# A change to a kernel

A Trainium2 kernel in raw Bass. Each change is traced through the code before it is run; then its result is given, and at the end why.

## The inputs

From the reference program:

~~~python
kernel_name = 'mk_vit_tower_cls_d1_tok_img1024_r4_669928'
~~~

The reference program's inputs, by name, type and shape:

~~~text
x: float32 [32, 256, 256, 1]
cls_tok: float32 [1, 1, 256]
L0_tok_Wa: float32 [1024, 1]
L0_tok_ba: float32 [1]
L0_tok_Wd1: float32 [3072, 3]
L0_tok_bd1: float32 [3]
L0_tok_Wd2: float32 [12288, 3]
L0_tok_bd2: float32 [3]
L0_tok_Wd3: float32 [49152, 3]
L0_tok_bd3: float32 [3]
L0_attn_R: float32 [256, 256]
L0_ffn_gate_w: float32 [8, 256]
L0_ffn_ln_gamma: float32 [256]
L0_ffn_ln_beta: float32 [256]
L0_ffn_fc1s: float32 [8, 1024, 256]
L0_ffn_b1s: float32 [8, 1024]
L0_ffn_fc2s: float32 [8, 256, 1024]
L0_ffn_b2s: float32 [8, 256]
~~~

## The kernel

This version passes the check below. Parts that the changes do not touch are left out, as marked.

~~~python
from contextlib import ExitStack
import concourse.bass as bass
from concourse import mybir
ALU = mybir.AluOpType
ACT = mybir.ActivationFunctionType
AX_X = mybir.AxisListType.X
F32 = mybir.dt.float32
F32R = mybir.dt.float32r
BF16 = mybir.dt.bfloat16
F16 = mybir.dt.float16
I32 = mybir.dt.int32
P = 128
NB = 32
NH = 2
D = 256
NT = 257
NE = 8
NF = 1024
KTOK = NB * NT // NE
NJ = 10
CG = 8
DG = D + NE
LEAF = 4
SLOTS = [P] * 8 + [KTOK - 8 * P]
CHUNKS = [(0, 3), (3, 6), (6, 9)]
TAIL_W = sum(SLOTS[6:])
EPS = 1e-5
MASKED = -1.0e9
PARTS = ((0, 0), (0, 1), (1, 0))
TESTS = 13
BITS = 26
CONST = {}
# ... lines 33 to 38 left out
NCONST = _at
def build_program(nc, x, cls_tok, Wa, ba, Wd1, bd1, Wd2, bd2, Wd3, bd3, R, gate_w, gate_wT, gamma, beta,
                  fc1T, b1, fc2T, b2, b2T, const, out, debug=None):
    ctx = ExitStack()
    with ctx:
        def sb(name, shape, dt=F32):
            return ctx.enter_context(nc.sbuf_tensor(name, shape, dt))
        def sem(name):
            return ctx.enter_context(nc.semaphore(name))
        rows = nc.dram_tensor("rows", [NB * NT, DG], F32).ap()
        out_rows = out.rearrange("b t d -> (b t) d")
        bank = [ctx.enter_context(nc.psum_tensor(f"bank{i}", [P, 512], F32)) for i in range(8)]
        Zb, Hb, Tb, Rb, Sb, Pb, Ab0, Ab1 = bank
        Ab = [Ab0, Ab1]
        Lb = [bank[0], bank[1], bank[6]]
        RB = [{1: [bank[3 * h + k][:, 0:384] for k in range(3)], 3: [bank[3 * h + k][:, 384:480] for k in range(3)],
               2: [bank[6][:, 0:192], bank[6][:, 192:384], bank[7][:, 0:192]]} for h in range(NH)]
        RA = [bank[3 * h][:, 480:512] for h in range(NH)]
        C = sb("C", [P, NCONST])
        def cst(name):
            return C[:, CONST[name][0]:CONST[name][1]]
        ident = cst("ident")
        identb = sb("identb", [P, P], BF16)
        causalb = sb("causalb", [P, P], BF16)
        Rw = sb("Rw", [P, 2, D])
        gwT = sb("gwT", [P, 2, NE])
        gam = sb("gam", [P, 2])
        bet = sb("bet", [P, 2])
        b1s = sb("b1s", [P, NE, 8])
        b2c = sb("b2c", [P, NE, 2])
        bandb = sb("bandb", [NB, NJ])
        mhalf = sb("mhalf", [P, 6])
        GL = sb("GL", [P, NB, NH, NE])
        GM = sb("GM", [P, NB, NH, NE])
        sd0 = sb("sd0", [P, NB, NH])
        dm = sb("dm", [P, NB, NH])
        GV = sb("GV", [P, NH, 2, 4, NB])
        V = sb("V", [P, 2, NT])
        ge = sb("ge", [P, 2, NT])
        eq = sb("eq", [P, 2, NT])
        sc = sb("sc", [P, 2, NT])
        one = sb("one", [P, NT])
        Tv = sb("Tv", [P, 2])
        Tc = sb("Tc", [P, 2])
        Tn = sb("Tn", [P, 2])
        Tp = sb("Tp", [P, 2])
        bit = sb("bit", [P, 2])
        cnt = sb("cnt", [P, 2], F16)
        sameh = sb("sameh", [P, P], F16)
        mm2 = sb("mm2", [P, 2])
        cgt = sb("cgt", [P, 2])
        need = sb("need", [P, 2])
        tot = sb("tot", [P, 2])
        beg = sb("beg", [P, 2])
        fin = sb("fin", [P, 2])
        begM = sb("begM", [P, 5, 2])
        finM = sb("finM", [P, 5, 2])
        TB = sb("TB", [P, 2, NT + 3], BF16)
        iot = sb("iot", [P, KTOK])
        ohu = sb("ohu", [P, KTOK], BF16)
        oh = sb("oh", [P, KTOK], BF16)
        SM = sb("SM", [P, 9, 3])
        rk = sb("rk", [P, 9])
        pos = sb("pos", [P, 9])
        jk = sb("jk", [P, NT], BF16)
        rowf = sb("rowf", [P, 9])
        idx = [sb(f"idx{i}", [P, 9], I32) for i in range(2)]
        sidx = [sb(f"sidx{i}", [P, 9], I32) for i in range(2)]
        b2b = [sb(f"b2b{i}", [P, D]) for i in range(2)]
        ot = [sb(f"ot{i}", [P, D]) for i in range(2)]
        bn0 = sb("bn0", [P, NH, 6])
        bn1 = sb("bn1", [P, NH, 6])
        sg = sb("sg", [P, NE])
        vcls = sb("vcls", [P, NE])
        cbs = sb("cbs", [P, D])
        cyp = sb("cyp", [P, D])
        phase = ExitStack()
        def sb(name, shape, dt=F32):
            return phase.enter_context(nc.sbuf_tensor(name, shape, dt))
        BIG = sb("BIG", [P, NB * NH * D])
        XS = BIG[:, :].rearrange("p (h g b c) -> p h g b c", h=NH, b=NB, c=CG)
        ARENA = sb("ARENA", [P, 10816])
        a = [0]
        def cut(n):
            a[0] += n
            assert a[0] <= 10816, a[0]
            return ARENA[:, a[0] - n:a[0]]
        WP = cut(NH * D * NJ).rearrange("p (h c j) -> p h c j", h=NH, c=D)
        bsum = [{lv: cut((D >> lv) * 3) for lv in (1, 2, 3)} for _ in range(NH)]
        band = {lv: cut(3 * (D >> lv) * 3).rearrange("p (k m) -> p k m", k=3) for lv in (1, 2, 3)}
        bandA = cut(32)
        Xc = [cut(NH * D).rearrange("p (h c) -> p h c", h=NH) for _ in range(2)]
        L1 = cut(NH * 128).rearrange("p (h c) -> p h c", h=NH)
        L2 = cut(NH * 64).rearrange("p (h c) -> p h c", h=NH)
        late, a[0] = a[0], 0
        Zw = cut(NH * D).rearrange("p (h c) -> p h c", h=NH)
        I2 = cut(NH * 64).rearrange("p (h c) -> p h c", h=NH)
        I1 = cut(NH * 128).rearrange("p (h c) -> p h c", h=NH)
        Q = [cut(NH * D).rearrange("p (h c) -> p h c", h=NH) for _ in range(2)]
        Ex = [cut(NH * DG).rearrange("p (h c) -> p h c", h=NH) for _ in range(4)]
        ERT = [cut(2 * D).rearrange("p (c t) -> p c t", c=2) for _ in range(2)]
        PTS = [cut(384) for _ in range(2)]
        U = [cut(NH * DG).rearrange("p (h c) -> p h c", h=NH) for _ in range(2)]
        assert a[0] <= late - 2 * NH * D - NH * 192
        a[0] = late
        Pr = [cut(388) for _ in range(2)]
        hc = [sb(f"hc{i}", [P, NH, D]) for i in range(4)]
        gwb = sb("gwb", [P, NE, D])
        clsb = sb("clsb", [P, D])
        ET = [sb(f"ET{i}", [P, 2, NT]) for i in range(2)]
        H1 = [sb(f"H1{i}", [P, NH, D]) for i in range(2)]
        Bs = [sb(f"Bs{i}", [P, NH, D]) for i in range(2)]
        Yp = [sb(f"Yp{i}", [P, NH, D]) for i in range(2)]
        ST = [sb(f"ST{i}", [P, 16]) for i in range(2)]
        A6 = sb("A6", [P, 6])
        N6 = [sb(f"N6{i}", [P, 6]) for i in range(2)]
        O1 = [sb(f"O1{i}", [P, 2]) for i in range(2)]
        nmx = [sb(f"nmx{i}", [P, 2]) for i in range(2)]
        rsm = [sb(f"rsm{i}", [P, 2]) for i in range(2)]
        W8 = sb("W8", [P, NB, 8])
        TUG = sb("TUG", [P, NB, NH, NE])
        TEG = sb("TEG", [P, NB, NH, NE])
        TST = sb("TST", [P, NB + 4, 16])
        LM = sb("LM", [CG * NJ, NB, CG])
        lgr = sb("lgr", [CG * NJ, NB])
        zz = sb("zz", [NB, NJ])
        z2 = sb("z2", [NB, NJ])
        bw = sb("bw", [NB, NJ])
        mx3 = sb("mx3", [NB, 3])
        bwT = sb("bwT", [NJ, NB])
        CX = sb("CX", [P, DG])
        ch = sb("ch", [P, DG])
        junk = sb("junk", [P, D])
        cst8 = sb("cst8", [P, 24])
        cbn = sb("cbn", [P, 6])
        cpw = sb("cpw", [P, 4])
        cgl = sb("cgl", [P, NE])
        phase.close()
        WH = [[ctx.enter_context(nc.sbuf_tensor(f"w{l}{'hl'[i]}{eh}", [P, k, n], F32R)) for i in range(2)]
              for l, k, n in ((1, 2, NF), (2, 8, D)) for eh in range(2)]
        w1s, w2s = WH[0:2], WH[2:4]
        hT = [[ctx.enter_context(nc.sbuf_tensor(f"h{'hl'[i]}{p}", [P, 8, 384], F32R)) for i in range(2)]
              for p in range(2)]
        yT = [None, None]
        yT[0] = ctx.enter_context(nc.sbuf_tensor("yh", [P, 2, 384], F32R))
        raw = ctx.enter_context(nc.sbuf_tensor("raw", [P, 2 * NF], F32))
        yT[1] = ctx.enter_context(nc.sbuf_tensor("yl", [P, 2, 384], F32R))
        yr = ctx.enter_context(nc.sbuf_tensor("yr", [P, 2, 384], F32))
        oT = ctx.enter_context(nc.sbuf_tensor("oT", [P, 2, TAIL_W], F32))
        hr = [ctx.enter_context(nc.sbuf_tensor(f"hr{i}", [P, 384], F32)) for i in range(2)]
        ob = [ctx.enter_context(nc.sbuf_tensor(f"ob{i}", [P, D], F32)) for i in range(3)]
        yg = [ctx.enter_context(nc.sbuf_tensor(f"yg{i}", [P, 9, DG], F32)) for i in range(2)]
        names = """ld_const ld_x0 ld_x1 ld_x2 ld_x3 ld_par ld_band0 ld_band1 ld_band2 ld_band3 ld_bias ld_cls cvt wp wp_part wp_v rep lg_mm lg_m lg_r z_mm z_c z_e bw_t bw_c w8_mm w8
            cls_d cls_p cls_a cls_t et0 cls_st cls_g zero
            xc xc_l z_done zw inv q h0 st0_b st0 var pow nrm hcE et et_ev er er_ev eg eg_ev sm nmax pexp pt pt_ev av u h1 rv
            st1_b st1 tug teg base yp tab base_st0 base_st1 yp_st0 yp_st1
            gt_c gt_t gt_v vt_st vsp_t vsp thr tc cn tk_c tk_mm
            ohd smm smc ixc ixd wld bld0 bld1 whi wlo hhi hlo yhi yr gat00 gat01 gat02 gat10 gat11 gat12 yt_t yt hmm hact om oadd omul omt oev obk scat0 scat1 scat2 idc""".split()
        s = {n: sem(n) for n in names}
        def after(eng, name, count):
            if not isinstance(count, int) or count > 0:
                eng.wait_ge(s[name], count)
        def apart(eng):
            eng.nop(nofuse=True)
        LAG = 4
        UNROLL = 4
        class Step:
            def __init__(self, i, k):
                self.n, self.p, self.r = i * UNROLL + k, k % 2, k % 4
                self.h = i * (UNROLL // 2) + k // 2
        HEAD, TAIL = 4, 28
        def steps(eng, emit):
            def images(i, k, bounded):
                return [Step(i, k)] + [Step(i, k + d) if not bounded or 0 <= k + d < NB else None
                                       for d in range(1, -LAG - 1, -1)]
            for k in range(HEAD):
                emit(*images(0, k, True))
            with eng.Fori(HEAD // UNROLL, TAIL // UNROLL) as i:
                for k in range(UNROLL):
                    emit(*images(i, k, False))
            for k in range(TAIL, NB + LAG):
                emit(*images(0, k, True))
        class Job:
            def __init__(self, el, k):
                self.el, self.eh, self.c = el + k // 6, k // 3 % 2, k % 3
                self.q, self.j, self.p = self.el * 2 + self.eh, el * 6 + k, k % 2
                self.e = self.el + 4 * self.eh
                self.q_next = not (isinstance(self.q, int) and self.q == NE - 1)
                self.t0, self.t1 = CHUNKS[self.c]
                self.w = sum(SLOTS[self.t0:self.t1])
        def place_bank(job, t):
            return bank[6 + t % 2] if isinstance(job.q, int) and job.q == 0 else bank[7]
        def early(prev, tiles):
            return tiles[:max(0, len(tiles) - 3)] if prev else tiles
        def spread(tiles, at, steps_):
            return [tile for i, tile in enumerate(tiles) if (i + 1) * steps_ // (len(tiles) + 1) == at]
        def back_bank(t):
            return bank[4 + t % 2][:, 0:D] if t < 8 else bank[4][:, D:2 * D]
        def jobs(eng, emit):
            def one(el, k):
                if isinstance(el, int) and el == 0 and k < 3:
                    both = [(3, t) for t in range(9)] + [(6, t) for t in range(9)]
                    tiles = both[(0, 5, 11)[k]:(5, 11, 18)[k]]
                else:
                    far = k // 3 * 3 + 6
                    tiles = [(far, t) for t in range(*((0, 2), (2, 5), (5, 9))[k % 3])]
                last = isinstance(el, int) and el == 3
                emit(Job(el, k - 1) if k or not isinstance(el, int) or el else None, Job(el, k),
                     Job(el, k + 1) if not last or k < 5 else None,
                     [(Job(el, f), t) for f, t in tiles if not last])
            for k in range(6):
                one(0, k)
            with eng.Fori(1, 3) as el:
                for k in range(6):
                    one(el, k)
            for k in range(6):
                one(3, k)
            emit(Job(3, 5), None, None, [])
        block = ctx.enter_context(nc.Block())
        @block.sync
        def _(sp):
            sp.dma_start(C[:, :], const).then_inc(s["ld_const"], 16)
            for lv, W in ((1, Wd3), (3, Wd1), (2, Wd2)):
                rows_ = D >> lv
                sp.dma_start(band[lv][0:rows_, :, :], W.rearrange("(k y x) j -> y k (x j)", k=3, y=rows_))\
                    .then_inc(s[f"ld_band{lv}"], 16)
            sp.dma_start(bandA[0:32, :], Wa.rearrange("(y x) j -> y (x j)", y=32)).then_inc(s["ld_band0"], 16)
            n = NB * NH * D // 4
            for q in range(4):
                sp.dma_start(BIG[:, q * n:(q + 1) * n], x[:, q * n:(q + 1) * n]).then_inc(s[f"ld_x{q}"], 16)
                if q == 0:
                    sp.dma_start(clsb[:, :], cls_tok.rearrange("a b d -> (a b) d").partition_broadcast(P)
                                 .rearrange("p a d -> p (a d)")).then_inc(s["ld_cls"], 16)
                    sp.dma_start(gwb[:, :, :], gate_w.unsqueeze(0).partition_broadcast(P)
                                 .rearrange("p a e d -> p (a e) d")).then_inc(s["ld_cls"], 16)
            sp.dma_start(Rw[:, :, :], R.rearrange("(c p) e -> p c e", p=P)).then_inc(s["ld_par"], 16)
            sp.dma_start(gwT[:, :, :], gate_wT).then_inc(s["ld_par"], 16)
            sp.dma_start(gam[:, :], gamma).then_inc(s["ld_par"], 16)
            sp.dma_start(bet[:, :], beta).then_inc(s["ld_par"], 16)
            sp.dma_start(b1s[:, :, :], b1).then_inc(s["ld_par"], 16)
            sp.dma_start(b2c[:, :, :], b2T).then_inc(s["ld_par"], 16)
            after(sp, "cls_g", 1)
            cls_out = out.rearrange("b t d -> b (t d)")[:, 0:D]
            cls_rows = rows.rearrange("(b t) d -> b (t d)", b=NB)
            sp.dma_start(cls_out, cbs[0:NB, :]).then_inc(s["cls_st"], 16)
            sp.dma_start(cls_rows[:, 0:D], cyp[0:NB, :]).then_inc(s["cls_st"], 16)
            sp.dma_start(cls_rows[:, D:DG], vcls[0:NB, :]).then_inc(s["cls_st"], 16)
            out_img = out.rearrange("b t d -> b (t d)")
            rows_img = rows.rearrange("(b t) d -> b (t d)", b=NB)
            def emit(_t, _nxt, _a, _b, _c, _d, m):
                if m:
                    dst = out_img[bass.ds(m.n, 1), D:].rearrange("b (h p d) -> p (b h) d", h=NH, p=P)
                    sp.wait_ge(s["base"], m.n + 1)
                    sp.dma_start(dst, Bs[m.p][:, :, :]).then_inc(s[f"base_st{m.p}"], 16)
                    dst = rows_img[bass.ds(m.n, 1), DG:].rearrange("b (h p d) -> p (b h) d", h=NH, p=P)[:, :, 0:D]
                    sp.wait_ge(s["yp"], m.n + 1)
                    sp.dma_start(dst, Yp[m.p][:, :, :]).then_inc(s[f"yp_st{m.p}"], 16)
            steps(sp, emit)
            def weights(el, eh, layer):
                q, e = el * 2 + eh, el + 4 * eh
                after(sp, "wlo", q * 2 + layer)
                if layer == 0:
                    sp.dma_start(raw[:, :], fc1T[bass.ds(e, 1), :, :].rearrange("e p c -> p (e c)"))\
                        .then_inc(s["wld"], 16)
                else:
                    sp.dma_start(raw[:, :], fc2T[bass.ds(e, 1), :, :].rearrange("e p c -> p (e c)"))\
                        .then_inc(s["wld"], 16)
                    after(sp, "oadd", (q - 1) * 6)
                    sp.dma_start(b2b[eh][:, :], b2[bass.ds(e, 1), :].partition_broadcast(P).rearrange("p e d -> p (e d)"))\
                        .then_inc(s[f"bld{eh}"], 16)
            sp.wait_ge(s["cls_g"], 1)
            weights(0, 0, 0)
            vt = rows_img[:, DG:].rearrange("b (h p e) -> p b h e", h=NH, p=P)[:, :, :, D:DG]
            sp.wait_ge(s["gt_v"], 2)
            for h in range(NH):
                sp.dma_start(vt[:, :, h, :], GL[:, :, h, :]).then_inc(s["vt_st"], 16)
            weights(0, 0, 1)
            weights(0, 1, 0)
            weights(0, 1, 1)
            with sp.Fori(1, 4) as el:
                for eh in range(2):
                    for layer in range(2):
                        weights(el, eh, layer)
            for r in range(3):
                sp.wait_ge(s[f"scat{r}"], 16 * 3 * NE)
        @block.gpsimd
        def _(po):
            g = nc.gpsimd
            g.memset(mhalf[:, :], -0.5).then_inc(s["zero"], 1)
            g.iota(iot[:, :], [[1, KTOK]], base=0, channel_multiplier=0, allow_small_or_imprecise_dtypes=True)\
                .then_inc(s["zero"], 1)
            po.wait_ge(s["cls_d"], 1)
            po.wait_ge(s["zero"], 1)
            g.tensor_tensor(cst8[:, 3:4], cst8[:, 2:3], mhalf[:, 0:1], ALU.pow).then_inc(s["cls_p"], 1)
            po.wait_ge(s["cls_d"], 2)
            g.tensor_tensor(cpw[:, 2:4], cpw[:, 0:2], mhalf[:, 0:2], ALU.pow).then_inc(s["cls_p"], 1)
            def columns(m):
                after(po, "xc", m.n)
                after(po, "z_done", m.n - 1)
                xv = XS[:, :, :, bass.ds(m.n, 1), :].rearrange("p h g b c -> p h g (b c)")
                x0, x1 = xv[:, :, :, 0::2], xv[:, :, :, 1::2]
                dst = Xc[m.p]
                g.tensor_tensor(L1.rearrange("p h (g c) -> p h g c", c=CG // 2), x0, x1, ALU.add).then_inc(s["xc_l"], 1)
                g.tensor_tensor(dst[:, :, 128:256].rearrange("p h (g c) -> p h g c", c=CG // 2), x0, x1, ALU.subtract)
                po.wait_ge(s["xc_l"], m.n * 2 + 1)
                g.tensor_tensor(L2[:, :, :], L1[:, :, 0::2], L1[:, :, 1::2], ALU.add).then_inc(s["xc_l"], 1)
                g.tensor_tensor(dst[:, :, 64:128], L1[:, :, 0::2], L1[:, :, 1::2], ALU.subtract)
                po.wait_ge(s["xc_l"], m.n * 2 + 2)
                g.tensor_tensor(dst[:, :, 0:32], L2[:, :, 0::2], L2[:, :, 1::2], ALU.add)
                g.tensor_tensor(dst[:, :, 32:64], L2[:, :, 0::2], L2[:, :, 1::2], ALU.subtract).then_inc(s["xc"], 1)
            def emit(t, nxt, _a, b, _c, _d, m):
                if b:
                    after(po, "hcE", b.n - 1)
                po.wait_ge(s["var"], t.n + 1)
                g.tensor_tensor(ST[t.p][:, 8:14], A6[:, :], mhalf[:, :], ALU.pow).then_inc(s["pow"], 1)
                if nxt:
                    columns(nxt)
                po.wait_ge(s["pow"], t.n + 1)
                g.tensor_copy(TST[:, bass.ds(t.n, 1), :].rearrange("p b k -> p (b k)"), ST[t.p][:, :])\
                    .then_inc(s["tab"], 1)
            for q in range(4):
                po.wait_ge(s[f"ld_x{q}"], 16)
            columns(Step(0, 0))
            steps(po, emit)
            def low(eh, q, layer):
                hi, lo = (w1s, w2s)[layer][eh]
                po.wait_ge(s["whi"], q * 2 + layer + 1)
                g.tensor_tensor(lo[:, :, :].rearrange("p a b -> p (a b)"), raw[:, :],
                                hi[:, :, :].rearrange("p a b -> p (a b)"), ALU.subtract).then_inc(s["wlo"], 1)
            low(0, 0, 0)
            low(0, 0, 1)
            tok = bass.IndirectOffsetOnAxis
            def gather(job):
                eh = job.eh
                for t, m in enumerate(SLOTS):
                    po.wait_ge(s["ixd"], job.q * 9 + t + 1)
                    apart(po)
                    g.indirect_dma_start(out=yg[eh][0:m, t, :], out_offset=None, in_=rows,
                                         in_offset=tok(ap=idx[eh][0:m, t:t + 1], axis=0))\
                        .then_inc(s[f"gat{eh}{t // 3}"], 16)
                if not isinstance(job.q, int) or job.q > 1:
                    for r in range(3):
                        po.wait_ge(s[f"scat{r}"], (job.q - 1) * 48)
                apart(po)
                g.tensor_copy(sidx[eh][:, 0:8], idx[eh][:, 0:8])
                g.tensor_copy(sidx[eh][0:SLOTS[8], 8:9], idx[eh][0:SLOTS[8], 8:9]).then_inc(s["idc"], 1)
            def scatter(job):
                for t in range(job.t0, job.t1):
                    m = SLOTS[t]
                    po.wait_ge(s["omul"], job.q * 9 + t + 1)
                    if t == 0:
                        po.wait_ge(s["idc"], job.q + 1)
                        for r in range(3):
                            after(po, f"scat{r}", job.q * 48)
                    apart(po)
                    g.indirect_dma_start(out=out_rows, out_offset=tok(ap=sidx[job.eh][0:m, t:t + 1], axis=0),
                                         in_=ob[t % 3][0:m, :], in_offset=None, compute_op=ALU.add)\
                        .then_inc(s[f"scat{t % 3}"], 16)
            po.wait_ge(s["cls_st"], 48)
            for q in range(2):
                po.wait_ge(s[f"base_st{q}"], 16 * NB // 2)
                po.wait_ge(s[f"yp_st{q}"], 16 * NB // 2)
            po.wait_ge(s["vt_st"], 32)
            gather(Job(0, 0))
            def emit(prev, cur, nxt, _tiles):
                if prev:
                    scatter(prev)
                if nxt and cur.q_next and cur.c != 1:
                    low(1 - cur.eh, cur.q + 1, cur.c // 2)
                if cur and cur.c == 0 and cur.q_next:
                    gather(Job(cur.el, cur.eh * 3 + 3))
            jobs(po, emit)
        @block.scalar
        def _(act):
            act.dma_start(bandb[:, 0:1], ba.unsqueeze(0).partition_broadcast(NB).rearrange("p a b -> p (a b)"))\
                .then_inc(s["ld_bias"], 16)
            for q, b in ((1, bd1), (4, bd2), (7, bd3)):
                act.dma_start(bandb[:, q:q + 3], b.unsqueeze(0).partition_broadcast(NB)
                              .rearrange("p a b -> p (a b)")).then_inc(s["ld_bias"], 16)
            A = nc.scalar
            for h in range(NH):
                for n, levels in enumerate(((1, 3), (2,))):
                    act.wait_ge(s["rep"], 2 * h + n + 1)
                    for lv in levels:
                        last = A.activation(bsum[h][lv], RB[h][lv][1], ACT.Copy)
                    last.then_inc(s["wp_v"], 1)
            act.wait_ge(s["cls_d"], 3)
            A.activation(cgl[:, :], cgl[:, :], ACT.Tanh).then_inc(s["cls_a"], 1)
            act.wait_ge(s["z_c"], 3)
            A.activation(z2[:, 1:NJ], z2[:, 1:NJ], ACT.Exp)
            A.activation(z2[:, 0:1], zz[:, 0:1], ACT.Exp, scale=-1.0).then_inc(s["z_e"], 1)
            def emit(t, _nxt, _a, b, c, d, m):
                if d:
                    after(act, "pt", d.n - 1)
                    after(act, "u", d.n - 1)
                    after(act, "rv", d.n - 1)
                    act.wait_ge(s["nmax"], d.n + 1)
                    A.activation(Pr[d.p][:, 0:129], Sb[:, 0:129], ACT.Exp, bias=nmx[d.p][:, 0:1],
                                 accum_out=rsm[d.p][:, 0:1])
                    A.activation(Pr[d.p][:, 129:386], Sb[:, 129:386], ACT.Exp, bias=nmx[d.p][:, 1:2],
                                 accum_out=rsm[d.p][:, 1:2]).then_inc(s["pexp"], 1)
                if c:
                    after(act, "sm", c.n - 1)
# ... lines 442 to 476 left out
            def high(eh, q, layer):
                hi = (w1s, w2s)[layer][eh][0]
                act.wait_ge(s["wld"], (q * 2 + layer + 1) * 16)
                A.activation(hi[:, :, :].rearrange("p a b -> p (a b)"), raw[:, :], ACT.Copy).then_inc(s["whi"], 1)
            def high_rows(job):
                act.wait_ge(s["yr"], job.j + 1)
                after(act, "hmm", job.j * 8)
                A.activation(yT[0][:, :, 0:job.w], yr[:, :, 0:job.w], ACT.Copy).then_inc(s["yhi"], 1)
# ... lines 485 to 522 left out
        def _(pe):
            T = nc.tensor
            pe.wait_ge(s["ld_const"], 16)
            def repeat(lv, h, out_, k):
                r = D >> lv + 1
                if lv == 3:
                    w, src = cst("rep3")[0:32, h * P:(h + 1) * P], slice(0, 32)
                else:
                    w, src = cst(f"rep{lv}")[h * r:(h + 1) * r, :], slice(h * r, (h + 1) * r)
                return T.matmul(out_, w, (bandA[src, :] if k is None else band[lv][src, k, :]), start=True, stop=True)
# ... lines 533 to 647 left out
            def place(job, t):
                n, m = job.q * 9 + t, SLOTS[t]
                if t == 0:
                    pe.wait_ge(s["ohd"], job.q + 1)
                after(pe, "smc", n - 1 if isinstance(job.q, int) and job.q == 0 else n)
                T.matmul(place_bank(job, t)[0:m, 0:NT + 3], oh[:, t * P:t * P + m], TB[:, job.eh, :], start=True,
                         stop=True).then_inc(s["smm"], 1)
            def turn(job):
                after(pe, "yt", job.j)
                pe.wait_ge(s[f"gat{job.eh}{job.c}"], 48 * (job.el + 1))
                for d in range(2):
                    for t in range(job.t0, job.t1):
                        m, at = SLOTS[t], (t - job.t0) * P
                        last = T.transpose(bank[2 + d][:, at:at + m], yg[job.eh][0:m, t, d * P:(d + 1) * P],
                                           ident[0:m, 0:m])
                last.then_inc(s["yt_t"], 1)
            def emit(prev, cur, nxt, tiles):
                if cur:
                    if cur.c == 0:
                        pe.wait_ge(s["wlo"], cur.q * 2 + 1)
                    pe.wait_ge(s["yt"], cur.j + 1)
                    for f in range(8):
# ... lines 670 to 673 left out
                        last.then_inc(s["hmm"], 1)
                        for tile in spread(early(prev, tiles), f, 8):
                            place(*tile)
                if nxt:
                    turn(nxt)
                if prev:
# ... lines 680 to 682 left out
                    for t in range(prev.t0, prev.t1) if prev.c < 2 else ():
# ... lines 684 to 690 left out
                        last.then_inc(s["om"], 1)
                        for tile in spread(tiles[-3:], t - prev.t0, 3):
                            place(*tile)
                    if prev.c == 2:
                        for d in range(2):
# ... lines 696 to 699 left out
                            last.then_inc(s["omt"], 1)
                            for tile in spread(tiles, d, 2):
                                place(*tile)
                        pe.wait_ge(s["oev"], prev.q * 2 + 2)
# ... lines 704 to 715 left out
        def _(dve):
# ... lines 717 to 748 left out
            def link(ins):
                k[0] += 1
                ins.then_inc(s["cls_t2"], 1)
                dve.wait_ge(s["cls_t2"], k[0])
# ... lines 753 to 928 left out
            def col(a, b, step=1, late=LAG):
                return TST[:, late:late + NB, a:b:step]
            def wide(ap):
                return ap.unsqueeze(3).to_broadcast(sh)
# ... lines 933 to 1019 left out
            def one_hot(job):
                after(dve, "smm", job.q * 9)
                v.tensor_scalar(ohu[:, :], iot[:, :], begM[:, bass.ds(job.el, 1), job.eh], None, ALU.is_ge)\
                    .then_inc(s["ohu"], 1)
                dve.wait_ge(s["ohu"], job.q + 1)
                v.scalar_tensor_tensor(out=oh[:, :], in0=iot[:, :], scalar=finM[:, bass.ds(job.el, 1), job.eh],
                                       in1=ohu[:, :], op0=ALU.is_lt, op1=ALU.mult).then_inc(s["ohd"], 1)
            def place(job, t):
# ... lines 1028 to 1034 left out
                B = place_bank(job, t)
# ... lines 1036 to 1052 left out
            def scaled(job):
                dve.wait_ge(s["yt_t"], job.j + 1)
                for d in range(2):
                    last = v.tensor_scalar(yr[:, d, 0:job.w], bank[2 + d][:, 0:job.w], gam[:, d:d + 1],
                                           bet[:, d:d + 1], ALU.mult, ALU.add)
                last.then_inc(s["yr"], 1)
            def low_rows(job):
                dve.wait_ge(s["yhi"], job.j + 1)
                v.tensor_tensor(yT[1][:, :, 0:job.w], yr[:, :, 0:job.w], yT[0][:, :, 0:job.w], ALU.subtract)\
                    .then_inc(s["yt"], 1)
            def emit(prev, cur, nxt, tiles):
                if cur:
                    for f in range(8):
                        n = cur.j * 8 + f + 1
                        dve.wait_ge(s["hhi"], n)
                        v.tensor_tensor(hT[cur.p][1][:, f, 0:cur.w], hr[f % 2][:, 0:cur.w],
                                        hT[cur.p][0][:, f, 0:cur.w], ALU.subtract).then_inc(s["hlo"], 1)
                        for tile in spread(early(prev, tiles), f, 8):
                            place(*tile)
                if nxt:
# ... lines 1073 to 1075 left out
                if prev:
                    if prev.c == 0:
                        dve.wait_ge(s[f"bld{prev.eh}"], (prev.el + 1) * 16)
                    for t in range(prev.t0, prev.t1) if prev.c < 2 else ():
# ... lines 1080 to 1085 left out
                        v.tensor_tensor(ot[t % 2][0:m, :], bank[4 + t % 2][0:m, 0:D], b2b[prev.eh][0:m, :], ALU.add)\
                            .then_inc(s["oadd"], 1)
                        for tile in spread(tiles[-3:], t - prev.t0, 3):
                            place(*tile)
                        if nxt and t == prev.t0:
                            low_rows(nxt)
                    if prev.c == 2:
                        for d in range(2):
# ... lines 1094 to 1099 left out
                            if nxt and d == 1:
                                low_rows(nxt)
                            for tile in spread(tiles, d, 2):
                                place(*tile)
            dve.wait_ge(s["ld_par"], 96)
# ... lines 1105 to 1116 left out
    def put(name, a):
        c[:a.shape[0], CONST[name][0]:CONST[name][1]] = a
# ... lines 1119 to 1166 left out
def kernel(x, cls_tok, L0_tok_Wa, L0_tok_ba, L0_tok_Wd1, L0_tok_bd1, L0_tok_Wd2, L0_tok_bd2, L0_tok_Wd3, L0_tok_bd3,
# ... lines 1168 to 1171 left out
    def lay(a, *shape):
        return np.ascontiguousarray(a).reshape(shape)
# ... lines 1174 to 1194 left out
    args = [nc.dram_tensor(f"in_{k}", a.shape, mybir.dt.from_np(a.dtype), kind="ExternalInput").ap()
            for k, a in arrays.items()]
    out = nc.dram_tensor("out_0", (NB, NT, D), F32, kind="ExternalOutput").ap()
# ... lines 1198 to 1201 left out
~~~

## The check

Each version is built for the chip and then run in the instruction-level simulator with its race detector on. The run must end, and the outputs must be finite and agree with the reference within bounds. A version can fail by a data race, a semaphore race, a deadlock, NaN or inf, wrong values, a read of memory that it has not written, or a refusal by the build. The simulator fills memory that was never written with NaN and refuses most reads of bytes that still belong to an earlier tile.

## Change 1, to the kernel above

~~~diff
--- before.py
+++ after.py
@@ -238,7 +238,7 @@
             def one(el, k):
                 if isinstance(el, int) and el == 0 and k < 3:
                     both = [(3, t) for t in range(9)] + [(6, t) for t in range(9)]
-                    tiles = both[(0, 5, 11)[k]:(5, 11, 18)[k]]
+                    tiles = both[(0, 3, 10)[k]:(3, 10, 18)[k]]
                 else:
                     far = k // 3 * 3 + 6
                     tiles = [(far, t) for t in range(*((0, 2), (2, 5), (5, 9))[k % 3])]
~~~

### Trace

1. One hunk, in `jobs.one`, reached only for `el == 0` and `k < 3`. The slice of `both` changes from 5, 6, 7 tiles to 3, 7, 8. It feeds `place` on PE (`smm`, `smc`, `ohd`, bank 7) and on DVE (`SM`, `idx`, `ixd`). No buffer, shape or count changes.

2. Does the new cut still cover the list? The slices are `both[0:3]`, `both[3:10]`, `both[10:18]`. That is (3,0..2); then (3,3..8),(6,0); then (6,1..8). All 18 appear once, in the old order. The `smm` number n = q*9+t therefore still rises one by one.

3. Does `spread` drop or repeat a tile? Position is `(i+1)*steps_//(len+1)`, always below `steps_`.
   - k=0: `prev` is None, so `early` keeps all three: f = 2, 4, 6.
   - k=1: 7 tiles, early 4 at f = 1, 3, 4, 6. The last three, (3,7),(3,8),(6,0), fall at 0, 1, 2 of prev's t = 0..2.
   - k=2: 8 tiles, early 5 at f = 1, 2, 4, 5, 6. The last three, (6,6..8), fall at t = 3, 4, 5.

   `prev.c` is 0 and 1 here, so the loop `for t in range(prev.t0, prev.t1)` really runs three times, and PE and DVE use the same expressions. Every tile is emitted once on both. No two share a slot. Early lengths 3, 4 and 5 also occurred under the old cut, 5 at k=0.

4. Places move later only: (3,3),(3,4) from k=0 to k=1; (6,0) within k=1; (6,1) from k=1 to k=2; (3,5..8) and (6,2..4) slightly later. Could lateness starve a consumer? Pool in `emit` k=0 runs `low(1, 1, 0)` and then `gather(Job(0, 3))`, whose waits are `ixd` 10 to 18. Both before and after the change it stays blocked until (3,8) is placed in k=1, formerly at t=0 and now at t=1.

5. What must PE and DVE pass before (3,8) that Pool issues after that gather? Pool's next work is `scatter(job 0)`, incrementing `scat0..2`, and then, in k=2, `scatter(job 1)` and `low(1,1,1)`.
   - PE in k=1: the printed `wlo` wait is for `cur.c == 0`, which is not job 1. `turn(job 2)` needs `gat02` at 48, from gather 0, already issued.
   - DVE at t=0 and t=1: `bld0` at 16, sent by `weights(0, 0, 1)` after `wlo` 1. `ot[0]` and `ot[1]` are on their first use.
   - The first three `ob[t % 3]` buffers have no earlier scatter to drain; the ACT wait lines that protect them are left out.
   - Weight loads: `weights(0,1,0)` needs `wlo` 2, and `weights(0,1,1)` needs `wlo` 3, given by `low(1,1,0)` ahead of the gather; `oadd` there is (1-1)*6 = 0.

   Nothing printed closes a cycle. The first reuse of an `ob` slot is t=3, in k=2, after (3,8) has gone through.

6. Job 3's rows: `turn(Job(0,3))` is `nxt` in k=2 and waits `gat10` at 48. All q=1 tiles are finished in k=1, so that gather can issue before it is required. For q=2 the gather comes in Pool's k=3 emit; (6,8) ends in k=2 at t=5, exactly as before.

7. Can `oh` be overwritten early? `one_hot` waits `smm` at q*9, 18 for q=2. PE issues smm 18 with (3,8) at t=1, and (6,0) follows at t=2, where PE waits `ohd` 3. Wherever the hidden DVE lines call `one_hot` within the place sequence, the sequence order is unchanged. PE gets past t=1 without `ohd` 3, so no cycle appears.

8. Bank 7: `place_bank` for q=1 and 2 gives `bank[7]` throughout. PE waits `smc` at n before each write; for (3,3) n=12. That serialises the matmul against the earlier reader, which the Trainium skill's PSUM page asks for by bank. `turn` uses banks 2 and 3; `oadd` reads banks 4 and 5. A shift in time does not alter this.

9. `idx[0]` is rewritten by q=2 tiles. Gather 0 and the `sidx` copy read it, and the DVE waits for that sit in lines left out. (6,0) and (6,1) now come later than before, so the overwrite does not move earlier. DVE scratch such as `jk` is covered by hidden lines 1036 to 1052; no tighter neighbouring pair arises.

10. Weighing: no fault found. The riskiest point is Pool's gather for q=1 waiting on `ixd` 18 while DVE carries two of job 0's output tiles first; it is closed because those two tiles need no `scat` and `low(1, 1, 0)` precedes the gather. Residual risk lies in unseen ACT and DVE waits. The forecast is a pass.

Verdict before the run: it passes the check (chance of passing: 92 in 100).

### Result

The version failed with a data race.

~~~text
PsumBankConflict: PSUM bank conflict (core 0): DVE READ(bank6) and the earlier PE WRITE(bank6) both use PSUM bank 6, partitions 0-31, and nothing orders them: the earlier instruction is PE instruction #990 and engine DVE is only synchronized with PE instructions through #972.
Prior Instruction I-4029 :  PE Matmult out=[dt.float32@bank6_set:[[512, 128], [1, 384]]] in=[dt.float32r@yh_set+384:[[768, 128], [1, 384]], dt.float32r@w1l0_set+1280:[[2048, 128], [1, 128]]] start_tensor_calc=False stop_tensor_calc=True tile_size=(128, 128) tile_position=(0, 0)  update:S[hmm]++1
Current Instruction I-8187 : DVE TensorCopy wait:S[smm]>=9 out=[dt.float32@SM_set+24:[[27, 4], [1, 3]]] in=[dt.float32@bank6_set+257:[[512, 4], [1, 3]]]  update:S[row_chain]++1
~~~

## Trying a fix

DVE's read of `bank6`, waiting `smm` >= 9 and writing `SM_set+24`, is tile 8 of expert slot 0, which `place_bank` puts in `bank[6]`. The earlier PE write, #990, reads `w1l0_set+1280`: 1280 = 1024 + 256, so d = 1, f = 2 of job 0; `Lb` likely gives that f its third entry, `bank[6]`. The `smc` wait of 9 in `place(3, 0)` held that write back. Five tiles put it at f = 8//6 = 1; three put it at 8//4 = 2, after the matmul. The changed slice line moved it. The repair can restore that wait before f = 2, whatever the cut. Waiting after f = 1, when `prev` is None, does so and keeps all slices. Later jobs follow it in PE order.

~~~diff
--- before.py
+++ after.py
@@ -673,4 +673,6 @@
                                             yT[k][:, d, 0:cur.w], start=(n == 0), stop=(n == 5))
                         last.then_inc(s["hmm"], 1)
+                        if f == 1 and not prev:
+                            pe.wait_ge(s["smc"], 9)
                         for tile in spread(early(prev, tiles), f, 8):
                             place(*tile)
~~~

PE now waits for all nine slot 0 tiles to be read before it overwrites bank 6, at the point where the passing kernel waited. DVE needs nothing from f = 2 to reach count 9, since that version met the same wait, so no deadlock should arise. The tenth `smc` increment needs a later PE place, so the count is safe. The remaining risk is a second fault among the left-out waits, hidden by this one. Chance of passing: 89 in 100.

The patched version passed the check.

The pass confirms that awaiting `smc` 9 between the f = 1 and f = 2 matmuls of job 0 orders the pair, with every tile slice kept; the patched version was not run on a chip. It cures the fault and gives up only the freedom to start f = 2 before that count, which the passing kernel lacked too. That `Lb` serves f = 2, and that count 9 follows tile 8's last read, rest on left-out lines; the first was marked likely, the second was not.

## Why change 1 failed

The message gives the rule: accesses by PE and DVE to one PSUM bank in the same 32-partition quadrant, here partitions 0-31, must be ordered. No q=0 `place` waits for tile 8's read, `smc` 9, so the next place carried that order, and PE's queue passed it on to the later matmul. A chip would be exposed too: by the Trainium skill's PSUM page, such accesses at once raise `PSUM_COLLISION`, and a read after the overwrite takes wrong values.

The trace in hindsight. Step 8 went wrong at "A shift in time does not alter this". Its sentence that `place_bank` gives `bank[7]` for q=1 and 2 is true, but it leaves q=0 out of account. The step named banks 2 to 5 and 7, but not `Lb`, whose third bank is 6, and it missed that moving a place also moves its wait `after(pe, "smc", ...)`.

Step 4 listed (3,3) onward and left out that (3,0) moves from f=1 to f=2, although step 3 had computed 2, 4, 6. Setting 8//6 against 8//4, beside `Lb` and the `n - 1` exception for q=0, would have pointed to the gap, though the lines that use `Lb` are left out. Steps 4 and 5 asked whether lateness starves a consumer or closes a cycle, never what the late wait had guarded. Step 10's "no fault found" falls with step 8.

To carry over. When a change moves a work item that contains a semaphore wait, list which later instructions on that engine relied on the wait at its old place, including writes to a PSUM bank shared under another name such as `Lb` and `place_bank`.
